# A change to a kernel

A Trainium2 kernel in Tile. Each change is traced through the code before it is run; then its result is given, and at the end why.

## The inputs

The reference program's inputs, by name, type and shape:

~~~text
L0_attn_x: float32 [32, 256, 128]
L0_attn_Wq: float32 [128, 128]
L0_attn_bq: float32 [128]
L0_attn_Wk: float32 [128, 128]
L0_attn_bk: float32 [128]
L0_attn_Wv: float32 [128, 128]
L0_attn_bv: float32 [128]
L0_attn_Wo: float32 [128, 128]
L0_attn_bo: float32 [128]
L0_ffn_w1_w: float32 [512, 128]
L0_ffn_w1_s: float32 [512]
L0_ffn_w2_w: float32 [512, 128]
L0_ffn_w2_s: float32 [512]
L0_ffn_h1_w: float32 [512, 512]
L0_ffn_h1_s: float32 [512]
L0_ffn_h2_w: float32 [512, 512]
L0_ffn_h2_s: float32 [512]
L0_ffn_w3_w: float32 [128, 512]
L0_ffn_w3_s: float32 [128]
~~~

## The kernel

This version passes the check below.

~~~python
from contextlib import ExitStack
import concourse.bass as bass
import concourse.tile as tile
from concourse import mybir
from concourse.masks import make_identity
from concourse._compat import with_exitstack
F32 = mybir.dt.float32
F32R = mybir.dt.float32r
BF16 = mybir.dt.bfloat16
AF = mybir.ActivationFunctionType
ALU = mybir.AluOpType
AX = mybir.AxisListType
PSUM = bass.MemoryType.PSUM
P = 128
B, T, D = 32, 256, 128
H, HD = 16, 8
W = 8
PAIRING, ROWS1, ROWS2 = 2, 62, 64
G, C = 4, 4
VCOLS = (HD + 1) * (H - 1) + 32
HID = 512
KC = HID // P
NPAIR = B // 2
TOK = 2 * T
NT = TOK // P
BIG = -(2.0**100)
EPS = 1e-5
class InOrder:
    def __init__(self, tc, engine):
        self.tc, self.engine = tc, engine
    def __getattr__(self, name):
        call = getattr(self.engine, name)
        return lambda *args, **kw: self.tc.keep_in_program_order(call(*args, **kw))
@with_exitstack
def tile_attn_ffn(
    ctx: ExitStack,
    tc: tile.TileContext,
    x: bass.AP,
    wqT: bass.AP,
    wkT: bass.AP,
    wvT: bass.AP,
    woT: bass.AP,
    bq: bass.AP,
    bk: bass.AP,
    bv: bass.AP,
    bo: bass.AP,
    w1T: bass.AP,
    w2T: bass.AP,
    h1T: bass.AP,
    h2T: bass.AP,
    w3T: bass.AP,
    s1: bass.AP,
    s2: bass.AP,
    sh1: bass.AP,
    sh2: bass.AP,
    s3: bass.AP,
    out: bass.AP,
):
    nc = tc.nc
    pe, vec, act, sp = (InOrder(tc, e) for e in (nc.tensor, nc.vector, nc.scalar, nc.sync))
    const = ctx.enter_context(tc.tile_pool(name="const", bufs=1))
    xv = x.rearrange("(n t p) d -> n p t d", t=NT, p=P)
    ov = out.rearrange("(n t p) d -> n p t d", t=NT, p=P)
    enter = ctx.enter_context
    xpool = enter(tc.tile_pool(name="xin", bufs=4))
    stats = enter(tc.tile_pool(name="stats", bufs=3))
    xtp = enter(tc.tile_pool(name="xtp", bufs=1))
    hlp = enter(tc.tile_pool(name="hlp", bufs=1))
    mp = enter(tc.tile_pool(name="mp", bufs=2))
    def load_x(n):
        t = xpool.tile([P, NT, D], F32, name=f"x_{n}", tag="x")
        sp.dma_start(out=t, in_=xv[n])
        return t
    xs = {0: load_x(0)}
    ident = const.tile([P, P], F32, name="ident")
    make_identity(nc, ident)
    ident_b = const.tile([P, P], BF16, name="ident_b")
    half = const.tile([P, NT], F32, name="half")
    nc.gpsimd.memset(half, -0.5)
    nothing = const.tile([P, 1], F32, name="nothing")
    qs = [const.tile([P, W, TOK], F32R, name=f"qs{i}") for i in range(2)]
    ks = [const.tile([P, W, TOK], F32R, name=f"ks{i}") for i in range(2)]
    wq_sb = const.tile([P, D], F32, name="wq_sb")
    wk_sb = const.tile([P, D], F32, name="wk_sb")
    bq_sb = const.tile([P, 1], F32, name="bq_sb")
    bk_sb = const.tile([P, 1], F32, name="bk_sb")
    wv_sb = const.tile([P, D], F32, name="wv_sb")
    bv_sb = const.tile([P, D], F32, name="bv_sb")
    wo_sb = const.tile([P, D], F32, name="wo_sb")
    bo_sb = const.tile([P, D], F32, name="bo_sb")
    tri_q = const.tile([P, P], BF16, name="tri_q")
    sctx = ctx.enter_context(ExitStack())
    setup = sctx.enter_context(tc.tile_pool(name="setup", bufs=1))
    raws = []
    for src, nm in ((wqT, "q"), (wkT, "k")):
        raw = setup.tile([P, D], F32, name=f"raw{nm}")
        act.dma_start(out=raw, in_=src)
        raws.append(raw)
    for dst, src in ((bq_sb, bq), (bk_sb, bk)):
        for p in range(2):
            act.dma_start(
                out=dst[64 * p : 64 * p + 64, :],
                in_=src.rearrange("(f p) d e -> p d e f", p=2)[p],
            )
    act.dma_start(out=wv_sb, in_=wvT)
    act.dma_start(out=bv_sb, in_=bv.to_broadcast([P, D]))
    act.dma_start(out=bo_sb, in_=bo.to_broadcast([P, D]))
    for a in range(G):
        act.dma_start(
            out=wo_sb[C * HD * a : C * HD * (a + 1), :],
            in_=woT[:, :, a, :].rearrange("c d o -> (c d) o"),
        )
    for raw, dst in zip(raws, (wq_sb, wk_sb)):
        vec.tensor_copy(
            dst.rearrange("i (p d g) -> i p d g", p=2, g=W),
            raw.rearrange("i (g p d) -> i p d g", p=2, g=W),
        )
    vec.tensor_scalar(wq_sb, wq_sb, HD**-0.5, None, ALU.mult)
    vec.tensor_scalar(bq_sb, bq_sb, HD**-0.5, None, ALU.mult)
    def constants(step, one, value, lo, hi, nm):
        t = setup.tile([4, TOK], F32, name=nm)
        nc.gpsimd.iota(
            t, pattern=[[0, 2], [step, T]], base=0, channel_multiplier=0,
            allow_small_or_imprecise_dtypes=True,
        )
        nc.gpsimd.affine_select(
            out=t, in_=t, pattern=[[0, TOK]], base=1, channel_multiplier=-1,
            compare_op=ALU.is_ge, fill=0.0,
        )
        nc.gpsimd.affine_select(
            out=t, in_=t, pattern=[[0, TOK]], base=-one, channel_multiplier=1,
            compare_op=ALU.not_equal, fill=1.0,
        )
        u = setup.tile([4, TOK], F32, name=nm + "_mask")
        nc.gpsimd.memset(u, value)
        nc.gpsimd.affine_select(
            out=u, in_=u, pattern=[[0, 2], [1, T]], base=2 * P - lo, channel_multiplier=-P,
            compare_op=ALU.is_ge, fill=0.0,
        )
        nc.gpsimd.affine_select(
            out=u, in_=u, pattern=[[0, 2], [-1, T]], base=hi - 2 * P, channel_multiplier=P,
            compare_op=ALU.is_ge, fill=0.0,
        )
        nc.gpsimd.tensor_tensor(t, t, u, ALU.add)
        return t
    ones = setup.tile([2, TOK], F32, name="ones")
    nc.gpsimd.memset(ones, 1.0)
    const_rows = {
        "q": constants(-1, 0, 1.0, 0, 63, "qconst"),
        "k": constants(1, 1, BIG, 64, 127, "kconst"),
    }
    def stack_constants(dst, nm, eng):
        rows = [(0, const_rows[nm][0:2, :]), (W, const_rows[nm][2:4, :])]
        if nm == "k":
            rows.append((ROWS1, ones))
        for p in range(2):
            for r, row in rows:
                at = 64 * p + r
                eng.dma_start(
                    out=dst[at : at + 2, :, :].bitcast(F32),
                    in_=row.unsqueeze(1).to_broadcast([2, W, TOK]),
                )
    zero = setup.tile([P, P], F32, name="zero")
    nc.gpsimd.memset(zero, 0.0)
    tr = setup.tile([P, P], F32, name="tr")
    nc.gpsimd.affine_select(
        out=tr, in_=zero, pattern=[[-1, P]], base=0, channel_multiplier=1,
        compare_op=ALU.is_ge, fill=BIG,
    )
    vaug = []
    for i in range(2):
        t = const.tile([P, NT, VCOLS], F32, name=f"vaug{i}")
        nc.gpsimd.memset(t, 1.0)
        vaug.append(t)
    layers = (("w1", w1T, 1), ("w2", w2T, 1), ("h1", h1T, KC), ("h2", h2T, KC))
    near = {
        nm: const.tile([P, k, HID], F32R, name=f"{nm}_near") for nm, _, k in layers
    }
    w3_sb = const.tile([P, KC, D], F32, name="w3_sb")
    s3_sb = const.tile([P, D], F32, name="s3_sb")
    sc = {}
    for nm in ("s1", "s2", "sh1", "sh2"):
        sc[nm] = const.tile([P, KC], F32, name=nm)
    def load_layers(pool):
        got = {}
        for nm, src, k in layers:
            got[nm] = pool.tile([P, k, HID], F32, name=f"{nm}_sb")
            sp.dma_start(out=got[nm], in_=src.rearrange("(k p) o -> p k o", p=P))
        return got
    def load_weights():
        for dst, src in (
            (sc["s1"], s1), (sc["s2"], s2), (sc["sh1"], sh1),
            (sc["sh2"], sh2), (s3_sb, s3.to_broadcast([P, D])),
            (w3_sb, w3T.rearrange("(k p) o -> p k o", p=P)),
        ):
            sp.dma_start(out=dst, in_=src)
        for k in range(KC):
            nc.gpsimd.tensor_tensor(w3_sb[:, k, :], w3_sb[:, k, :], s3_sb, ALU.mult)
    def layernorm(y, dst, nm):
        st = stats.tile([P, NT, 6], F32, name=f"st{nm}", tag="st")
        mv = stats.tile([P, NT, 2], F32, name=f"mv{nm}", tag="mv")
        rs = stats.tile([P, NT], F32, name=f"rs{nm}", tag="rs")
        for t in range(NT):
            vec.bn_stats(st[:, t, :], y[:, t, :])
        for t in range(NT):
            vec.bn_aggr(mv[:, t, :], st[:, t, :])
        vec.tensor_scalar(rs, mv[:, :, 1], EPS, None, ALU.add)
        nc.gpsimd.tensor_tensor(rs, rs, half, ALU.pow)
        yield
        for t in range(NT):
            vec.tensor_scalar(
                dst[:, t, :], y[:, t, :], mv[:, t, 0:1], rs[:, t : t + 1], ALU.subtract, ALU.mult
            )
    ps_s1 = enter(tc.tile_pool(name="ps_s1", bufs=1, space=PSUM))
    ps_s2 = enter(tc.tile_pool(name="ps_s2", bufs=1, space=PSUM))
    ps_w = enter(tc.tile_pool(name="ps_w", bufs=4, space=PSUM))
    def work(nm):
        return ps_w.tile([P, 512], F32, name=nm, tag="work")
    pairs = {}
    def prepare(func):
        act.activation(nothing, half[:, 0:1], func)
    def halves(n, ps, bias, nm):
        hi = hlp.tile([P, TOK], F32R, name=f"{nm}hi_{n}", tag=f"{nm}hi")
        act.activation(hi, ps, AF.Identity, bias=bias)
        lo = hlp.tile([P, TOK], F32R, name=f"{nm}lo_{n}", tag=f"{nm}lo")
        vec.scalar_tensor_tensor(
            lo, ps, bias, hi.bitcast(F32), ALU.add, ALU.subtract
        )
        return hi, lo
    def stack(n, nm):
        for r, part in enumerate({"q": (0, 0, 1, 1), "k": (0, 1, 0, 1)}[nm]):
            sp.dma_start(
                out=pairs[n][nm][PAIRING + r :: W, :, :].bitcast(F32),
                in_=pairs[n][nm + "s"][part].bitcast(F32),
            )
    def project(n):
        xn = xs[n]
        if n + 1 < NPAIR:
            xs[n + 1] = load_x(n + 1)
        pt = work(f"pxT_{n}")
        for t in range(NT):
            pe.transpose(pt[:, t * P : (t + 1) * P], xn[:, t, :], ident)
        xT = xtp.tile([P, TOK], F32, name=f"xT_{n}", tag="xT", bufs=2)
        vec.tensor_copy(xT, pt)
        for t in range(NT):
            nc.gpsimd.tensor_tensor(xn[:, t, :], xn[:, t, :], bo_sb, ALU.add)
        yield
        pq = work(f"pq_{n}")
        pe.matmul(pq, lhsT=wq_sb, rhs=xT, start=True, stop=True)
        q = halves(n, pq, bq_sb, "q")
        yield
        pk = work(f"pk_{n}")
        pe.matmul(pk, lhsT=wk_sb, rhs=xT, start=True, stop=True)
        k = halves(n, pk, bk_sb, "k")
        m = mp.tile([P, 2, 2, H], F32, name=f"m_{n}", tag="m")
        pairs[n] = dict(
            q=qs[n % 2], k=ks[n % 2], qs=q, ks=k, m=m, xT=xT, xb=xs.pop(n)
        )
    def project_values(n):
        xT, v = pairs[n]["xT"], vaug[n % 2]
        pairs[n]["v"] = v
        pv = work(f"pv_{n}")
        for t in range(NT):
            pe.matmul(
                pv[:, t * D : (t + 1) * D], lhsT=xT[:, t * P : (t + 1) * P], rhs=wv_sb,
                start=True, stop=True,
            )
        for t in range(NT):
            vec.tensor_tensor(
                v[:, t, 0 : (HD + 1) * H].rearrange("p (h d) -> p h d", d=HD + 1)[:, :, 0:HD],
                pv[:, t * D : (t + 1) * D].rearrange("p (h d) -> p h d", d=HD),
                bv_sb.rearrange("p (h d) -> p h d", d=HD),
                ALU.add,
            )
    def mask(s, width):
        pe.matmul(
            s, lhsT=ident_b, rhs=tri_q.unsqueeze(1).to_broadcast([P, width, P]),
            start=False, stop=True,
        )
    def row_maxima(n, i, pool, tag):
        q, k, m = (pairs[n][w] for w in "qkm")
        mv = m.rearrange("i b c (p g) -> i p g b c", p=2)
        a, part = divmod(i, 3)
        if part < 2:
            g = 2 * a + part
            s = pool.tile([P, 2, 2, T], F32, name=f"s1_{n}_{g}", tag=tag)
            for b in range(2):
                for p in range(2):
                    rows = slice(64 * p, 64 * p + ROWS1)
                    pe.matmul(
                        s[:, p, b, :], lhsT=q[rows, g, b * T + P : (b + 1) * T],
                        rhs=k[rows, g, b * T : (b + 1) * T], start=(b == 0), stop=False,
                    )
            for p in range(2):
                mask(s[:, p, :, P:T], 2)
            vec.tensor_reduce(mv[:, :, g, :, 1], s, AX.X, ALU.max, negate=True)
            return
        s = pool.tile([P, 2, 2, 2, P], F32, name=f"s1_{n}_{a}d", tag=tag)
        for h in range(2):
            for b in range(2):
                for p in range(2):
                    rows = slice(64 * p, 64 * p + ROWS1)
                    i0 = b * T
                    pe.matmul(
                        s[:, p, h, b, :], lhsT=q[rows, 2 * a + h, i0 : i0 + P],
                        rhs=k[rows, 2 * a + h, i0 : i0 + P],
                        start=(h == 0 and b == 0), stop=False,
                    )
        for p in range(2):
            mask(s[:, p].rearrange("i h b j -> i (h b) j"), 4)
        vec.tensor_reduce(
            mv[:, :, 2 * a : 2 * a + 2, :, 0], s, AX.X, ALU.max, negate=True
        )
    def maxima_to_rows(n):
        q, m = pairs[n]["q"], pairs[n]["m"]
        pm = work(f"pm_{n}")
        for t in range(NT):
            pe.transpose(pm[0:H, t * P : (t + 1) * P], m[:, t // 2, t % 2, :], ident)
        hi = mp.tile([H, TOK], F32R, name=f"mhi_{n}", tag="mhi", bufs=1)
        act.copy(hi, pm[0:H, :])
        lo = mp.tile([H, TOK], F32R, name=f"mlo_{n}", tag="mlo", bufs=1)
        vec.tensor_tensor(lo, pm[0:H, :], hi.bitcast(F32), ALU.subtract)
        for p in range(2):
            for r, part in enumerate((hi, lo)):
                at = 64 * p + ROWS1 + r
                sp.dma_start(
                    out=q[at : at + 1, :, :].bitcast(F32),
                    in_=part[W * p : W * (p + 1), :].bitcast(F32),
                )
    def weigh(n, i):
        q, k = (pairs[n][w] for w in "qk")
        a, part = divmod(i, 3)
        es = pairs[n].setdefault(("e", a), [])
        if part < 2:
            g = 2 * a + part
            s = ps_s2.tile([P, 2, 2, T], F32, name=f"s2_{n}_{g}", tag="s2")
            for b in range(2):
                for p in range(2):
                    rows = slice(64 * p, 64 * p + ROWS2)
                    pe.matmul(
                        s[:, p, b, :], lhsT=k[rows, g, b * T : b * T + P],
                        rhs=q[rows, g, b * T : (b + 1) * T], start=(b == 0), stop=(b == 1),
                    )
            e = ep.tile([P, 2, 2, T], F32, name=f"e_{n}_{g}", tag="e")
            on_diagonal = e[:, :, :, 0:P].rearrange("j p b i -> j (p b) i")
        else:
            s = ps_s2.tile([P, 2, 2, 2, P], F32, name=f"s2_{n}_{a}d", tag="s2")
            for h in range(2):
                for b in range(2):
                    for p in range(2):
                        rows = slice(64 * p, 64 * p + ROWS2)
                        j0 = b * T + P
                        pe.matmul(
                            s[:, p, h, b, :], lhsT=k[rows, 2 * a + h, j0 : j0 + P],
                            rhs=q[rows, 2 * a + h, j0 : j0 + P],
                            start=(h == 0 and b == 0), stop=(h == 1 and b == 1),
                        )
            e = ep.tile([P, 2, 2, 2, P], F32, name=f"e_{n}_{a}d", tag="e")
            on_diagonal = e.rearrange("j p h b i -> j (p h b) i")
        act.activation(e, s, AF.Exp)
        nc.gpsimd.affine_select(
            out=on_diagonal, in_=on_diagonal, pattern=[[0, on_diagonal.shape[1]], [1, P]],
            base=0, channel_multiplier=-1, compare_op=ALU.is_ge, fill=0.0,
        )
        es.append(e)
    def outputs(n, a):
        v = pairs[n]["v"]
        *first, second = pairs[n][("e", a)]
        pa = work(f"pa_{n}_{a}").rearrange("c (b i) -> c b i", b=2)
        for b in range(2):
            for jc in range(2):
                for c in range(C):
                    h, p = c // 2, c % 2
                    pe.matmul(
                        pa[32 * c : 32 * (c + 1), b, jc * P :],
                        lhsT=v[:, 2 * b + jc, (HD + 1) * (C * a + c) : (HD + 1) * (C * a + c) + 32],
                        rhs=second[:, p, h, b, :] if jc else first[h][:, p, b, :],
                        start=(jc == 0), stop=(jc == 1), tile_position=(0, 32 * c),
                    )
            if b == 0:
                yield
        oT = op.tile([P, TOK], F32, name=f"oT_{n}_{a}", tag="oT")
        act.copy(oT, pa.rearrange("c b i -> c (b i)"))
        yield
        if a == 0:
            pairs[n]["on"] = op.tile([P, NT, D], F32, name=f"on_{n}", tag="on", bufs=1)
        on = pairs[n]["on"]
        po = work(f"pt_{n}_{a}").rearrange("i (t c d) -> i t c d", t=NT, c=C)
        for t in range(NT):
            pe.transpose(po[:, t].rearrange("i c d -> i (c d)"), oT[:, t * P : (t + 1) * P], ident)
        rec = mp.tile([P, NT, C, 1], F32, name=f"rec_{n}_{a}", tag="rec")
        vec.reciprocal(rec, po[:, :, :, HD : HD + 1])
        vec.tensor_tensor(
            on[:, :, C * HD * a : C * HD * (a + 1)].rearrange("i t (c d) -> i t c d", d=HD),
            po[:, :, :, 0:HD], rec.to_broadcast([P, NT, C, HD]), ALU.mult,
        )
    def finish(n):
        on = pairs[n]["on"]
        pt = work(f"pon_{n}")
        for t in range(NT):
            pe.transpose(pt[:, t * P : (t + 1) * P], on[:, t, :], ident)
        onT = op.tile([P, TOK], F32, name=f"onT_{n}", tag="onT", bufs=1)
        vec.tensor_copy(onT, pt)
        yield
        po = work(f"po_{n}")
        for t in range(NT):
            pe.matmul(
                po[:, t * D : (t + 1) * D], lhsT=onT[:, t * P : (t + 1) * P], rhs=wo_sb,
                start=True, stop=True,
            )
        y = yp.tile([P, NT, D], F32, name=f"y_{n}", tag="y")
        vec.tensor_tensor(
            y, po.rearrange("p (t d) -> p t d", d=D), pairs[n]["xb"], ALU.add
        )
        x1 = x1p.tile([P, NT, D], F32, name=f"x1_{n}", tag="x1")
        yield
        yield from layernorm(y, x1, f"a_{n}")
        pairs[n] = dict(x1=x1)
    def turn(n, exact):
        pt = work(f"px1T_{n}")
        for t in range(NT):
            pe.transpose(pt[:, t * P : (t + 1) * P], pairs[n]["x1"][:, t, :], ident)
        x1T = xtp.tile([P, 2, TOK], F32R, name=f"x1T_{n}", tag="x1T")
        if exact:
            act.copy(x1T[:, 0, :], pt)
            vec.tensor_tensor(x1T[:, 1, :], pt, x1T[:, 0, :].bitcast(F32), ALU.subtract)
        else:
            x1T = x1T.bitcast(F32)
            vec.tensor_copy(x1T[:, 0, :], pt)
        pairs[n]["x1T"] = x1T
    def product(ps, w, parts, start, stop):
        for i, part in enumerate(parts):
            pe.matmul(
                ps, lhsT=w, rhs=part, start=start and i == 0,
                stop=stop and i == len(parts) - 1,
            )
    def feed(n, exact, ws, hp):
        x1T = pairs[n]["x1T"]
        parts = range(2 if exact else 1)
        kind = F32R if exact else F32
        h = hp.tile([P, len(parts), KC, TOK], kind, name=f"h0_{n}", tag="even")
        for o in range(KC):
            cols = slice(o * P, (o + 1) * P)
            pa = work(f"pw1_{n}_{o}")
            product(pa, ws["w1"][:, 0, cols], [x1T[:, i, :] for i in parts], True, True)
            pb = work(f"pw2_{n}_{o}")
            product(pb, ws["w2"][:, 0, cols], [x1T[:, i, :] for i in parts], True, True)
            sg = gp.tile([P, TOK], F32, name=f"sg_{n}_{o}", tag="sg")
            act.activation(sg, pa, AF.Silu, scale=sc["s1"][:, o : o + 1])
            whole = gp.tile([P, TOK], F32, name=f"h0w_{n}_{o}", tag="whole") if exact else h[:, 0, o, :]
            vec.scalar_tensor_tensor(
                whole, pb, sc["s2"][:, o : o + 1], sg, ALU.mult, ALU.mult
            )
            if exact:
                vec.tensor_copy(h[:, 0, o, :], whole)
                vec.tensor_tensor(
                    h[:, 1, o, :], whole, h[:, 0, o, :].bitcast(F32), ALU.subtract
                )
            yield
        prepare(AF.Gelu)
        for w, s, nm in ((ws["h1"], sc["sh1"], "odd"), (ws["h2"], sc["sh2"], "even")):
            split = exact and nm == "odd"
            got = hp.tile(
                [P, 1 + split, KC, TOK], F32R if split else F32, name=f"h{nm}_{n}", tag=nm
            )
            for os in ((0, 1), (2,), (3,)):
                ph = {o: work(f"p{nm}_{n}_{o}") for o in os}
                for ks in ((0, 1, 2), (3,)):
                    for o in os:
                        for k in ks:
                            product(
                                ph[o], w[:, k, o * P : (o + 1) * P],
                                [h[:, i, k, :] for i in parts], k == 0, k == KC - 1,
                            )
                for o in os:
                    whole = got[:, 0, o, :]
                    if split:
                        whole = gp.tile([P, TOK], F32, name=f"h1w_{n}_{o}", tag="whole")
                        act.activation(got[:, 0, o, :], ph[o], AF.Gelu, scale=s[:, o : o + 1])
                    act.activation(whole, ph[o], AF.Gelu, scale=s[:, o : o + 1])
                    if split:
                        vec.tensor_tensor(
                            got[:, 1, o, :], whole, got[:, 0, o, :].bitcast(F32), ALU.subtract
                        )
                    yield
            h = got
        prepare(AF.Exp)
        pairs[n]["h"] = h[:, 0]
    def inexact_weights():
        found = const.tile([P, 10], F32, name="found")
        at = 0
        for nm, _, k in layers:
            for c in range(k):
                whole, part = loaded[nm][:, c, :], near[nm][:, c, :]
                act.copy(part, whole)
                differ = gp.tile([P, HID], F32, name=f"differ_{at}", tag="whole")
                vec.tensor_tensor(differ, whole, part.bitcast(F32), ALU.not_equal)
                vec.tensor_reduce(found[:, at : at + 1], differ, AX.X, ALU.add)
                at += 1
                yield
        ones = const.tile([P, 1], F32, name="ones_col")
        nc.gpsimd.memset(ones, 1.0)
        count = work("pcount")
        pe.matmul(count[0:1, 0:10], lhsT=ones, rhs=found, start=True, stop=True)
        total = const.tile([1, 1], F32, name="total")
        vec.tensor_reduce(total, count[0:1, 0:10], AX.X, ALU.add)
        number = const.tile([1, 1], mybir.dt.int32, name="number")
        vec.tensor_copy(number, total)
        pairs["inexact"] = number
    def last(n):
        h = pairs[n]["h"]
        po = work(f"pw3_{n}").rearrange("p (t d) -> p t d", d=D)
        for t in range(NT):
            if t:
                yield
            for k in range(KC):
                pe.matmul(
                    po[:, t, :], lhsT=h[:, k, t * P : (t + 1) * P], rhs=w3_sb[:, k, :],
                    start=(k == 0), stop=(k == KC - 1),
                )
        y = yp.tile([P, NT, D], F32, name=f"y2_{n}", tag="y")
        vec.tensor_tensor(y, po, pairs[n]["x1"], ALU.add)
        z = yp.tile([P, NT, D], F32, name=f"z_{n}", tag="z")
        yield
        yield from layernorm(y, z, f"f_{n}")
        sp.dma_start(out=ov[n], in_=z)
        del pairs[n]
    def run(gen):
        for _ in gen:
            pass
    for n, zero in ((0, vec), (1, nc.gpsimd)):
        ahead = project(n)
        next(ahead)
        zero.memset(qs[n].bitcast(F32), 0.0)
        next(ahead)
        zero.memset(ks[n].bitcast(F32), 0.0)
        run(ahead)
        for nm, dst in (("q", qs[n]), ("k", ks[n])):
            stack_constants(dst, nm, act if nm == "k" and n == 0 else sp)
            stack(n, nm)
        project_values(n)
        if n == 0:
            vec.tensor_copy(ident_b, ident)
            vec.tensor_copy(tri_q, tr)
    load_weights()
    sctx.close()
    ep = enter(tc.tile_pool(name="ep", bufs=5))
    op = enter(tc.tile_pool(name="op", bufs=2))
    yp = enter(tc.tile_pool(name="yp", bufs=2))
    x1p = enter(tc.tile_pool(name="x1p", bufs=3))
    gp = enter(tc.tile_pool(name="gp", bufs=2))
    lctx = ctx.enter_context(ExitStack())
    loaded = load_layers(lctx.enter_context(tc.tile_pool(name="loaded", bufs=1)))
    for i in range(3 * G):
        row_maxima(0, i, *((ps_s1, "s1"), (ps_s2, "s2"))[i % 2])
    maxima_to_rows(0)
    def step(n, exact=None, ws=None, hp=None):
        side = iter(())
        settling = last(n - 2) if n > 1 else iter(()) if n else inexact_weights()
        ahead = project(n + 2) if n + 2 < NPAIR else iter(())
        for i in range(3 * G):
            weigh(n, i)
            if n + 1 < NPAIR:
                row_maxima(n + 1, i, ps_s1, "s1")
            next(side, None)
            if n and i == 8:
                turn(n - 1, exact)
            if i in (0, 1, 2, 3, 4, 6) or not n:
                next(settling, None)
            if i in (5, 7, 9):
                next(ahead, None)
            if i % 3 == 2:
                run(side)
                side = outputs(n, i // 3)
        run(settling)
        run(ahead)
        if n + 2 < NPAIR:
            stack(n + 2, "q")
            stack(n + 2, "k")
        def rest():
            yield from side
            yield
            if n + 1 < NPAIR:
                maxima_to_rows(n + 1)
                yield
            if n + 2 < NPAIR:
                project_values(n + 2)
                yield
            yield from finish(n)
        if n:
            prepare(AF.Silu)
        due = rest()
        for _ in feed(n - 1, exact, ws, hp) if n else ():
            next(due, None)
        run(due)
    def others(exact, ws, hp):
        for n in range(1, NPAIR):
            step(n, exact, ws, hp)
        run(last(NPAIR - 2))
        turn(NPAIR - 1, exact)
        run(feed(NPAIR - 1, exact, ws, hp))
        run(last(NPAIR - 1))
    step(0)
    pairs.pop("inexact")
    lctx.close()
    kept = dict(xs), {n: dict(pair) for n, pair in pairs.items()}
    if True:
        with tc.tile_pool(name="hp", bufs=1) as hp:
            others(True, near, hp)
    xs.update(kept[0])
    pairs.update(kept[1])
def kernel(**inputs):
    import numpy as np
    import concourse.bacc as bacc
    from concourse.bass_utils import run_bass_kernel_spmd as run
    a = {k.split("_", 1)[1]: np.asarray(v) for k, v in inputs.items()}
    def heads(w):
        w = w.reshape(G, C, HD, *w.shape[1:])
        return w.transpose(1, 2, 0, *range(3, w.ndim))
    def scale(s):
        return s.reshape(KC, P).T
    ins = {
        "x": a["attn_x"].reshape(B * T, D),
        "wqT": a["attn_Wq"].T,
        "wkT": a["attn_Wk"].T,
        "wvT": a["attn_Wv"].T,
        "woT": heads(a["attn_Wo"].T),
        "bq": heads(a["attn_bq"]),
        "bk": heads(a["attn_bk"]),
        "bv": a["attn_bv"].reshape(1, D),
        "bo": a["attn_bo"].reshape(1, D),
        "w1T": a["ffn_w1_w"].T,
        "w2T": a["ffn_w2_w"].T,
        "h1T": a["ffn_h1_w"].T,
        "h2T": a["ffn_h2_w"].T,
        "w3T": a["ffn_w3_w"].T,
        "s1": scale(a["ffn_w1_s"]),
        "s2": scale(a["ffn_w2_s"]),
        "sh1": scale(a["ffn_h1_s"]),
        "sh2": scale(a["ffn_h2_s"]),
        "s3": a["ffn_w3_s"].reshape(1, D),
    }
    nc = bacc.Bacc("TRN2", target_bir_lowering=False, num_devices=1)
    arrays, args = {}, []
    for name, v in ins.items():
        v = np.ascontiguousarray(v)
        arrays[f"in_{name}_dram"] = v
        args.append(
            nc.dram_tensor(
                f"in_{name}_dram", v.shape, mybir.dt.from_np(v.dtype), kind="ExternalInput"
            ).ap()
        )
    args.append(nc.dram_tensor("out_dram", (B * T, D), F32, kind="ExternalOutput").ap())
    with tile.TileContext(nc) as tc:
        tile_attn_ffn(tc, *args)
    r = run(nc, [arrays], core_ids=[0])
    return r.results[0]["out_dram"].reshape(B, T, D)
~~~

## The check

Each version is built for the chip and then run in the instruction-level simulator with its race detector on. The run must end, and the outputs must be finite and agree with the reference within bounds. A version can fail by a data race, a semaphore race, a deadlock, NaN or inf, wrong values, a read of memory that it has not written, or a refusal by the build. The simulator fills memory that was never written with NaN and refuses most reads of bytes that still belong to an earlier tile. Tile gives a tile its slot at its first write; tiles of one tag take their slots in the order in which the code first writes them, while other ready work may be reordered; a deadlock over slots is found when the kernel is built.

## Change 1, to the kernel above

~~~diff
--- before.py
+++ after.py
@@ -434,7 +434,7 @@
                 ps, lhsT=w, rhs=part, start=start and i == 0,
                 stop=stop and i == len(parts) - 1,
             )
-    def feed(n, exact, ws, hp):
+    def feed(n, exact, ws, hp, gp):
         x1T = pairs[n]["x1T"]
         parts = range(2 if exact else 1)
         kind = F32R if exact else F32
@@ -493,7 +493,7 @@
             for c in range(k):
                 whole, part = loaded[nm][:, c, :], near[nm][:, c, :]
                 act.copy(part, whole)
-                differ = gp.tile([P, HID], F32, name=f"differ_{at}", tag="whole")
+                differ = once.tile([P, HID], F32, name=f"differ_{at}", tag="differ", bufs=2)
                 vec.tensor_tensor(differ, whole, part.bitcast(F32), ALU.not_equal)
                 vec.tensor_reduce(found[:, at : at + 1], differ, AX.X, ALU.add)
                 at += 1
@@ -548,13 +548,13 @@
     op = enter(tc.tile_pool(name="op", bufs=2))
     yp = enter(tc.tile_pool(name="yp", bufs=2))
     x1p = enter(tc.tile_pool(name="x1p", bufs=3))
-    gp = enter(tc.tile_pool(name="gp", bufs=2))
     lctx = ctx.enter_context(ExitStack())
-    loaded = load_layers(lctx.enter_context(tc.tile_pool(name="loaded", bufs=1)))
+    once = lctx.enter_context(tc.tile_pool(name="once", bufs=1))
+    loaded = load_layers(once)
     for i in range(3 * G):
         row_maxima(0, i, *((ps_s1, "s1"), (ps_s2, "s2"))[i % 2])
     maxima_to_rows(0)
-    def step(n, exact=None, ws=None, hp=None):
+    def step(n, exact=None, ws=None, hp=None, gp=None):
         side = iter(())
         settling = last(n - 2) if n > 1 else iter(()) if n else inexact_weights()
         ahead = project(n + 2) if n + 2 < NPAIR else iter(())
@@ -590,25 +590,31 @@
         if n:
             prepare(AF.Silu)
         due = rest()
-        for _ in feed(n - 1, exact, ws, hp) if n else ():
+        for _ in feed(n - 1, exact, ws, hp, gp) if n else ():
             next(due, None)
         run(due)
-    def others(exact, ws, hp):
+    def others(exact, ws, hp, gp):
         for n in range(1, NPAIR):
-            step(n, exact, ws, hp)
+            step(n, exact, ws, hp, gp)
         run(last(NPAIR - 2))
         turn(NPAIR - 1, exact)
-        run(feed(NPAIR - 1, exact, ws, hp))
+        run(feed(NPAIR - 1, exact, ws, hp, gp))
         run(last(NPAIR - 1))
     step(0)
-    pairs.pop("inexact")
+    inexact = nc.values_load(pairs.pop("inexact"), min_val=0, max_val=P * HID * 10)
     lctx.close()
     kept = dict(xs), {n: dict(pair) for n, pair in pairs.items()}
-    if True:
-        with tc.tile_pool(name="hp", bufs=1) as hp:
-            others(True, near, hp)
+    with tc.If(inexact == 0) as branch:
+        with tc.tile_pool(name="hp", bufs=1) as hp, tc.tile_pool(name="gp", bufs=2) as gp:
+            others(True, near, hp, gp)
     xs.update(kept[0])
     pairs.update(kept[1])
+    with branch.Else():
+        with (
+            tc.tile_pool(name="ws", bufs=1) as wp, tc.tile_pool(name="hp", bufs=1) as hp,
+            tc.tile_pool(name="gp", bufs=2) as gp,
+        ):
+            others(False, load_layers(wp), hp, gp)
 def kernel(**inputs):
     import numpy as np
     import concourse.bacc as bacc
~~~

### Trace

1. Hunks, in the diff's order.
- `feed` takes `gp` as an argument. The tags `sg` and `whole` now come from the pool passed in.
- `inexact_weights` takes `differ` from `once`, tag `differ`, two slots of [128, 512] F32 (2048 B per partition each).
- The outer `gp` pool goes. `once` opens in `lctx`, and `load_layers(once)` fills it with four tiles.
- `step` and `others` pass `gp` along.
- `pairs.pop("inexact")` becomes `nc.values_load(...)` with bounds 0 and `P * HID * 10`.
- `if True` becomes `tc.If(inexact == 0)` holding `hp` and `gp`. A new `branch.Else()` holds `ws`, `hp` and `gp`, and calls `others(False, load_layers(wp), hp, gp)`.

2. Name `gp`: can anything read it unbound? Its uses are `sg`, `h0w` and `h1w` in `feed`, all through the parameter. `step(0)` passes None, but `for _ in feed(...) if n else ()` never calls `feed` at n = 0. `others` forwards it to every `step` and to the final `feed`. `inexact_weights` uses `once`, which is bound before `step(0)` starts the generator. Closed.

3. `differ`: ten chunks (1+1+4+4). Each is written by `vec.tensor_tensor` and read by the next `vec.tensor_reduce`. Chunk 0 takes slot 0, chunk 1 slot 1, and chunk 2 takes slot 0 after chunk 0's reduce. Chunk 9 takes slot 1 after chunk 7. At n = 0 `settling` advances on each of the 12 trips, so ten yields and the tail finish, and `run(settling)` covers the rest. All this precedes `lctx.close()`. `found` columns 0..9 are all written before the count matmul.

4. Persistent SBUF, per partition in bytes with small tiles rounded up to 32. Const: `qs` and `ks` 65536, `near` 20480, `vaug` 2 × 2688 = 5376, `ident` 512, the two BF16 tiles 512, `wq`/`wk` 1024, four value and output tiles 2048, `w3_sb` 2048, `s3_sb` 512. Small ones: `half`, `nothing`, two biases, four scales, `found` 64, three scalars, 416 in all. Sum 98464.
Other pools: xin 8192, stats 480, xtp 8192, hlp 8192, mp 512+4096+128 = 4736, ep 20480, op 8192, yp 8192, x1p 6144. Sum 72800. Base 171264.

5. Peaks against about 208 KiB, the usable figure in the Trainium skill's "SBUF — State Buffer".
- During `once`: 171264 + 20480 + 4096 = 195840.
- If branch: `even` 16384, `odd` 16384, `gp` 2 × 2 × 2048 = 8192. Total 212224, slack about 600 B. The earlier version held the same set at once.
- Else branch: `ws` 20480. `even` and `odd` have one part, 8192 each. In `gp` only `sg` is made, because `whole` is `h[:, 0, o, :]` or `got[:, 0, o, :]`, so 4096. Total 212224 again.
Moving `gp` inside is what lets the second branch fit, since an outer 8192 would have given 216320. Space closes.

6. The condition's value: `number` is int32 [1, 1], written by `vec.tensor_copy` from `total`. Each entry of `found` is at most 512; over 128 partitions and 10 chunks the count is at most 655360, which equals `P * HID * 10`. That is below 2^24, so F32 holds it exactly. The tile is in `const`, so closing `lctx` does not free it. The load reads a tracked tile after its writer.

7. Python state between branches. After `step(0)`, `xs` holds {3} and `pairs` holds {0, 1, 2}. `kept` copies each inner dict. The If run adds `x1T`, `h` and `("e", a)` to the live dicts, replaces `pairs[n]` in `finish`, and empties both dicts by the end. Does a mutable object leak through the shallow copy? `("e", a)` for pair 1 is first created inside `step(1)`, so no list is shared. `xs.update(kept[0])` and `pairs.update(kept[1])` now stand before `Else`, and restore x_3 and pairs 0..2. No device instruction is traced between the If and its Else.

8. Data reuse across branches: the If branch adds `bo_sb` into x_3 and overwrites `qs`/`ks`. Would the Else then see modified bytes? Only one branch runs at run time, so each starts from the bytes left by `step(0)`. `load_layers(wp)` sits inside the Else and fills all four F32 weights before `feed` reads them.

9. Slots across the branches. The `x` tag has four slots. At entry x_1, x_2 and x_3 are live, and both branches use them. Straight-line, step n holds x_n, x_{n+1}, x_{n+2} and loads x_{n+3}: four. In the If, x_4 takes x_0's slot, and x_5 in step 2 needs x_1's, whose last use on that path is in `finish(1)`. If releases were counted over both branches' text, x_1 would stay held and x_5 could never start. The printed lines do not show how the builder treats a tile used on both sides. Treating the branches as alternatives gives four slots on each path. This stays a risk, not a shown fault.

10. Else arithmetic. `turn` with exact False views `x1T` as F32 and writes part 0. `parts` is `range(1)`, so only part 0 is read. `w1`, `w2`, `h1` and `h2` are F32 against F32 operands, with no F32R mix. `h` parts number one and `[h[:, i, k, :] for i in parts]` matches. The result is full F32 and correct for any weights. The `odd` and `even` tags at `bufs=1` follow each other as in the exact path: h0 is last read for `hodd` before `heven` first writes.

11. PSUM: the pools are opened outside, and `s1` [P,2,2,256] F32 is 4096 B = 2 banks, `s2` 2 banks, `work` 4 banks: 8 in all, unchanged. No new GpSimd or DMA instruction touches PSUM. The Trainium skill's "PSUM — Partial Sum Buffer" gives 8 banks per partition.

12. Pool nesting: `once` closes before `hp` and `gp` open, and those close at the branch's end before `ws` opens. New tiles in the freed area follow the readers of `loaded`, the `act.copy` and `not_equal` of step 0. The closing order is a proper stack.

13. Weighing: state, names, space and ranges all close. The riskiest new access is the Else's use of x_1..x_3 and `x1_0` after the If has recycled their slots; `kept` and the two `update` lines supply the handles, and exclusive execution keeps the bytes. The remaining doubt is the builder's slot accounting across branches and the slack of about 600 B. The forecast is that the version passes, with a slot deadlock at build as the main alternative.

Verdict before the run: it passes the check (chance of passing: 77 in 100).

### Result

The version deadlocked.

~~~text
DeadlockException: Deadlock detected!
Tile x_5_1683 (needed by I-1684, InstDMACopy from kernel.py::33) is waiting for a slot of tag 'x' of pool 'xin' (bufs=4); all of that tag's slots are held by x_1_172, x_2_229, x_3_608, x_4_1075.
If the tiles on a line above must be live at the same time, raise bufs= for their tag or give some of them another tag.
  line 660, in kernel: with tile.TileContext(nc) as tc:
~~~

## Trying a fix

Step 9 names this fault as its risk: x_5 waits while x_1, x_2, x_3 and x_4 fill the four slots of 'xin'. Each branch must own its copies of x_1 to x_3, since three more slots exceed the slack of about 600 B; m_2 likewise spans both.

~~~diff
--- before.py
+++ after.py
@@ -236,5 +236,5 @@
     def project(n):
         xn = xs[n]
-        if n + 1 < NPAIR:
+        if n + 1 < NPAIR and n != 2:
             xs[n + 1] = load_x(n + 1)
         pt = work(f"pxT_{n}")
@@ -253,7 +253,6 @@
         pe.matmul(pk, lhsT=wk_sb, rhs=xT, start=True, stop=True)
         k = halves(n, pk, bk_sb, "k")
-        m = mp.tile([P, 2, 2, H], F32, name=f"m_{n}", tag="m")
         pairs[n] = dict(
-            q=qs[n % 2], k=ks[n % 2], qs=q, ks=k, m=m, xT=xT, xb=xs.pop(n)
+            q=qs[n % 2], k=ks[n % 2], qs=q, ks=k, xT=xT, xb=xs.pop(n)
         )
     def project_values(n):
@@ -279,4 +278,6 @@
         )
     def row_maxima(n, i, pool, tag):
+        if i == 0:
+            pairs[n]["m"] = mp.tile([P, 2, 2, H], F32, name=f"m_{n}", tag="m")
         q, k, m = (pairs[n][w] for w in "qkm")
         mv = m.rearrange("i b c (p g) -> i p g b c", p=2)
@@ -595,4 +596,12 @@
         run(due)
     def others(exact, ws, hp, gp):
+        for n in (1, 2, 3):
+            xn = load_x(n)
+            if n == 3:
+                xs[n] = xn
+            else:
+                for t in range(NT):
+                    nc.gpsimd.tensor_tensor(xn[:, t, :], xn[:, t, :], bo_sb, ALU.add)
+                pairs[n]["xb"] = xn
         for n in range(1, NPAIR):
             step(n, exact, ws, hp, gp)
~~~

The early x_1 and x_2 end before the If; each branch reloads them, adds bo_sb again and loads x_3, so x_4 takes the fourth slot and x_5 follows finish(1). SBUF totals stay as they were. x1_0 still spans both branches, but with it held two of three x1 slots serve x1_{n-1} and x1_n. m_2 now begins inside each branch. The main doubt is a further branch fault that the deadlock hid. Chance of passing: 80 in 100.

The patched version passed the check.

The patched version, not run on a chip, ends within bounds. This cures the slot cycle and keeps the `If` and `Else`. It gives up `x_3`'s load ahead of the branch, and repeats two loads and their `bo_sb` adds. "must own" is too strong: about 5,600 B freed elsewhere would allow seven slots. Moving `m_2` was not tested alone; with it held, the other of its tag's two slots still served `m_3` onward.

## Why change 1 failed

A tile's slot is released only after all its traced accessors, and a tile written before a `tc.If` and used inside it keeps its slot until the whole `If` ends. That is Tile's rule, and both the deadlock and the pass of the patched version agree with it. Before the change the body was traced under a Python `if True`, with no `tc.If` around it, so each `finish(n)` held the last reader of its x tile and the next load could follow it.

On a chip. The build stops while the instructions are being ordered, so no program exists and nothing reaches a chip.

The trace in hindsight. Step 9 found the exact place and then dropped it: "Treating the branches as alternatives gives four slots on each path. This stays a risk, not a shown fault." It assumed without support that slots are counted per branch, although the printed `kept` and the two `update` lines put readers of `x_1`, `x_2` and `x_3` in both bodies.

Step 8, "Only one branch runs at run time", is true of the bytes but says nothing about build-time slots. Step 13 speaks of the `Else` using `x_1`..`x_3` "after the If has recycled their slots"; those slots cannot be recycled before the whole `If` ends. It counts the handles from `kept` in the version's favour, when it is the use inside the `If` of tiles written before it that prolongs the tiles' lives.

The sums in steps 4 and 5 recount correctly, as does the `pairs` and `xs` state in step 7.

To carry over. When a change traces under a `tc.If` a body that uses tiles written before it, count each such tile as held through the whole `If`, and check that the body's rotation of that tag still fits the remaining slots.
